# A change to a kernel

A Trainium2 kernel in raw Bass. Each change is traced through the code before it is run; then its result is given, and at the end why.

## The inputs

From the reference program:

~~~python
kernel_name = 'mk_perceiver_d1_seqx_r8_c9f770'
~~~

The reference program's inputs, by name, type and shape:

~~~text
x: float32 [4, 128, 128]
ctx_1024: float32 [4, 2048, 128]
L0_xattn_rel_pos_emb: float32 [32, 16]
L0_xattn_sa_norm_g: float32 [6, 128]
L0_xattn_sa_wq: float32 [6, 128, 1024]
L0_xattn_sa_wkv: float32 [6, 128, 128]
L0_xattn_sa_wo: float32 [6, 1024, 128]
L0_xattn_sa_out_g: float32 [6, 128]
L0_xattn_sa_null_kv: float32 [6, 2, 64]
L0_xattn_ca_norm_g: float32 [6, 128]
L0_xattn_ca_wq: float32 [6, 128, 1024]
L0_xattn_ca_wkv: float32 [6, 128, 128]
L0_xattn_ca_wo: float32 [6, 1024, 128]
L0_xattn_ca_out_g: float32 [6, 128]
L0_xattn_ca_null_kv: float32 [6, 2, 64]
L0_xattn_ff_norm_g: float32 [6, 128]
L0_xattn_ff_w1: float32 [6, 128, 1024]
L0_xattn_ff_w2: float32 [6, 512, 128]
L0_xattn_final_g: float32 [128]
L0_xattn_proj_w: float32 [128, 128]
L0_attn_ln_w: float32 [128]
L0_attn_ln_b: float32 [128]
L0_attn_wq: float32 [16, 128, 8]
L0_attn_wk: float32 [16, 128, 8]
L0_attn_wv: float32 [16, 128, 8]
L0_attn_wo: float32 [128, 128]
L0_ffn_wf: float32 [128, 128]
L0_ffn_uf: float32 [128, 128]
L0_ffn_bf: float32 [128]
L0_ffn_wi: float32 [128, 128]
L0_ffn_ui: float32 [128, 128]
L0_ffn_bi: float32 [128]
L0_ffn_wc: float32 [128, 128]
L0_ffn_uc: float32 [128, 128]
L0_ffn_bc: float32 [128]
L0_ffn_wo: float32 [128, 128]
L0_ffn_uo: float32 [128, 128]
L0_ffn_bo: float32 [128]
L0_ffn_in_c: float32 [128]
~~~

## The kernel

This version passes the check below. Parts that the changes do not touch are left out, as marked.

~~~python
from contextlib import ExitStack
import concourse.bass as bass
from concourse import mybir
ALU = mybir.AluOpType
# ... lines 5 to 10 stand in the diff
M = 2048
KT_N = M // 128
FF = 512
NBUCK = 32
EPS = 1e-5
GH = 4
NG = H // GH
QCOL = GH * N
UNIT = 1024.0
SIM_SCALE = 16.0 / (UNIT * UNIT)
RUNS = L * B
# ... lines 22 to 28 stand in the diff
C_FINAL, C_LNW, C_LNB, C_BF, C_BI, C_BC, C_INC = range(7)
class Links:
    def __init__(self, eng, sem, base):
        self.eng, self.sem, self.base, self.k = eng, sem, base, 0
    def __call__(self, ins):
        self.k += 1
        ins.then_inc(self.sem, 1)
        self.eng.wait_ge(self.sem, self.base + self.k)
def build(nc, x, ctxT, wpack, gcols, gout, null_k, null_v, tail_w, tail_cols, bo, emb,
          c_pack, out):
    with ExitStack() as ctx:
        def sb(name, shape, dt=F32):
            return ctx.enter_context(nc.sbuf_tensor(name, shape, dt))
# ... lines 42 to 44 left out
        def sem(name):
            if name not in sems:
                sems[name] = ctx.enter_context(nc.semaphore(name))
            return sems[name]
        def dram(name, shape):
            return nc.dram_tensor(name, shape, F32, kind="Internal").ap()
        psS = psum("psS", [128, SLOTS, 512])
        psO = psum("psO", [128, 2, 512])
        psA = psum("psA", [128, 512])
        psL = psum("psL", [128, 2, 512])
# ... lines 55 to 62 left out
        sinT = C[:, 544:576]
        hmask = C[:, 576:592]
        ident16 = sb("ident16", [128, 128], F16)
        emb_sb = sb("emb_sb", [NBUCK, H])
# ... lines 67 to 75 stand in the diff
        x_in = sb("x_in", [128, B, D])
        xs = sb("xs", [128, B, D])
        class Rows:
            def __init__(self, tag):
# ... lines 80 to 87 left out
        front = Rows("front")
        back = Rows("back")
# ... lines 90 to 100 left out
        QT = sb("QT", [128, 2, H * N], F16)
        KTs = sb("KTs", [128, 2, 128], F16)
        Vs = sb("Vs", [128, 128])
        ctx_sb = sb("ctx_sb", [128, M])
        kraw = sb("kraw", [128, KT_N, DH])
        ksq = sb("ksq", [128, KT_N, DH])
# ... lines 107 to 113 stand in the diff
        nks = sb("nks", [2 * L, 3, DH], F16)
        NKC = sb("NKC", [128, 2, 2 * L], F16)
        nkcs = sb("nkcs", [128, 2], F16)
        nkc = sb("nkc", [128, 2, 2], F16)
        rows_sb = sb("rows_sb", [33, H * N])
        E0 = rows_sb[0:1, :]
        NV = rows_sb[32:33, 0:2 * L * 128].rearrange("p (l d) -> p l d", d=128)
        nvs = sb("nvs", [1, 128])
# ... lines 122 to 143 stand in the diff
        block = ctx.enter_context(nc.Block())
        FRONT_LINKS, BACK_LINKS = 18, 11
# ... lines 146 to 176 stand in the diff
            def window(core, back, front):
                for s in range(STEPS_ALL):
                    if core is not None and core_step is not None:
                        core_step(s, *core)
                    for name in plan.get(s, ()):
                        part = {"b": back, "f": front, "e": core}[name[0]]
                        if part is not None:
                            stages[name](*part)
            window(None, None, (0, 0))
            window((0, 0), None, (1, 1))
            with eng.Fori(0, (RUNS - 2) // 2) as k:
                window((k * 2 + 1, 1), (k * 2, 0), (k * 2 + 2, 0))
                window((k * 2 + 2, 0), (k * 2 + 1, 1), (k * 2 + 3, 1))
            window((RUNS - 1, 1), (RUNS - 2, 0), None)
            window(None, (RUNS - 1, 1), None)
        @block.sync
        def _(sp):
            for dst, src in ((C[:], c_pack), (emb_sb[:], emb), (gcol[:], gcols), (nk[:], null_k),
# ... lines 195 to 202 stand in the diff
            sp.dma_start(bias0, ET[0:H, 384:512]).then_inc(sem("bias_out"), 16)
            sp.wait_ge(sem("bias_out"), 48)
            for i in range(2):
                sp.dma_start(toeplitz[i].rearrange("p (h n) -> p h n", n=N),
# ... lines 207 to 228 stand in the diff
            sp.wait_ge(sem("out"), 16 * B)
        @block.gpsimd
        def _(pool):
            nc.gpsimd.memset(neghalf[:], -0.5).then_inc(sem("pool_consts"), 1)
            nc.gpsimd.memset(Vs[:, DH:128], 1.0).then_inc(sem("pool_consts"), 1)
# ... lines 234 to 239 left out
                nc.gpsimd.tensor_tensor(out_, in_, neghalf[0:out_.shape[0], 0:width], ALU.pow).then_inc(sem(done), 1)
            power(rn[0:12, 0:1], ssc[0:12, 0:1], 1, "null_ss", 1, "null_rn")
            pool.wait_ge(sem("ET_exp"), 4)
# ... lines 243 to 249 stand in the diff
                return lambda n, par: power(rows.rstd[:], rows.ve[:], 1, tag + "_var", n + 1, tag + "_rstd")
            def head_power(tag, width):
                return lambda n, par: power(rn[:, 0:width], ssc[:, 0:width], width, tag + "_ss", n + 1, tag + "_rn")
            drive(pool, PLAN_POOL, {
                "f_sa": row_power(front, "sa"), "f_sa_q": head_power("sa", 17), "f_out": row_power(front, "sao"),
# ... lines 255 to 261 left out
        def _(dve):
            nc_v = nc.vector
            def layernorm(link, rows, tag, n, src, dst):
# ... lines 265 to 267 left out
                nc_v.tensor_scalar(rows.ve[:], rows.mv[:, 1:2], EPS, None, ALU.add).then_inc(sem(tag + "_var"), 1)
# ... lines 269 to 276 left out
            nc_v.tensor_scalar(ssc[0:12, 0:1], ss[0:12, 0:1], 1e-24, 1.0 / (UNIT * UNIT), ALU.max, ALU.mult).then_inc(sem("null_ss"), 1)
# ... lines 278 to 281 left out
            nc_v.tensor_tensor(nks[:, 1, :], nkn[:], nks[:, 0, :], ALU.subtract).then_inc(sem("null_split"), 1)
            dve.wait_ge(sem("null_T"), 1)
            nc_v.tensor_copy(NKC[:], psLh[0][:, 0:2, 0:2 * L]).then_inc(sem("NKC"), 1)
# ... lines 285 to 288 left out
            src, dst = 512, 640
            shift = 1
            while shift < N:
# ... lines 292 to 294 left out
                src, dst = dst, src
                shift *= 2
            nc_v.tensor_copy(ET[0:H, 256:384], ET[0:H, src:src + N]).then_inc(sem("bias_ready"), 1)
            nc_v.tensor_tensor(ET[0:H, 384:512], ET[0:H, 128:256], ET[0:H, src:src + N], ALU.subtract).then_inc(sem("bias_ready"), 1)
            for g in range(4):
                dve.wait_ge(sem("flip_mm"), g + 1)
                dve.wait_ge(sem("bias_in"), 64)
                nc_v.tensor_tensor(ET[:, g * 512:(g + 1) * 512], psFour[g],
                                   rowmax[:, g * 512:(g + 1) * 512], ALU.subtract).then_inc(sem("ET_sub"), 1)
            dve.wait_ge(sem("x_in"), 16)
            dve.wait_ge(sem("pool_consts"), POOL_CONSTS)
# ... lines 306 to 313 stand in the diff
            def norms(tag, heads):
                def stage(n, par):
                    dve.wait_ge(sem(tag + "_sq"), n + 1)
                    links["front"](nc_v.tensor_reduce(ss[:, 0:heads], qsq[:, 0:heads, :], AX_X, ALU.add))
                    nc_v.tensor_tensor(ssc[:, 0:heads], ss[:, 0:heads], tiny[:, 0:heads], ALU.max).then_inc(sem(tag + "_ss"), 1)
                return stage
            def split(tag, heads):
                def stage(n, par):
                    dve.wait_ge(sem(tag + "_rn"), n + 1)
                    nc_v.tensor_tensor(qn[:, 0:heads, :], qraw[:, 0:heads, :],
                                       rn[:, 0:heads].unsqueeze(2).broadcast_to([128, heads, DH]), ALU.mult).then_inc(sem(tag + "_qn"), 1)
# ... lines 325 to 334 stand in the diff
            def turned(rows, tag, k, src):
                def stage(n, par):
# ... lines 337 to 353 stand in the diff
                link(nc_v.tensor_scalar(front.x[:], xs[:, n % B, :], 1.0, None, ALU.mult))
                link(nc_v.tensor_scalar(nkcs[:], NKC[:, :, n // B], 1.0, None, ALU.mult))
                link(nc_v.tensor_scalar(nvs[:], NV[:, n // B, :], 1.0, None, ALU.mult))
                link(nc_v.tensor_scalar(nkc[:, par], NKC[:, :, n // B + L], 1.0, None, ALU.mult))
                nc_v.tensor_scalar(nv[:, par], NV[:, n // B + L, :], 1.0, None, ALU.mult).then_inc(sem("null_ready"), 1)
            def f_rot(n, par):
# ... lines 360 to 366 left out
                links["front"](nc_v.tensor_tensor(pb[:, :, :, 1], pairs[:, :, :, 0], sinb[:, :, :, 1], ALU.mult))
                nc_v.tensor_tensor(first, rota, rotb, ALU.add).then_inc(sem("sa_rot"), 1)
            def f_KT_sa(n, par):
                dve.wait_ge(sem("sa_kT"), n + 1)
                nc_v.tensor_copy(KTs[:], psLh[0][:, 0:2, :]).then_inc(sem("sa_KT"), 1)
            def weigh(g, null):
                def stage(n, par):
                    if null:
                        dve.wait_ge(sem("sa_nexp"), n * NG + g + 1)
                        nc_v.tensor_tensor(Psn[:, g % 2, :], Psn[:, g % 2, :], E0[:, g * QCOL:(g + 1) * QCOL], ALU.mult).then_inc(sem("sa_np"), 1)
                    else:
                        dve.wait_ge(sem("sa_exp"), n * NG + g + 1)
# ... lines 379 to 393 stand in the diff
                links["front"](nc_v.tensor_reduce(ss[:, 0:16], ksq[:], AX_X, ALU.add))
                nc_v.tensor_scalar(ssc[:, 0:16], ss[:, 0:16], 1e-24 / (UNIT * UNIT), None, ALU.max).then_inc(sem("kv_ss"), 1)
            def f_ksplit(n, par):
                dve.wait_ge(sem("kv_rn"), n + 1)
                nc_v.tensor_tensor(kn[:], kraw[:], rn[:, 0:16].unsqueeze(2).broadcast_to([128, 16, DH]), ALU.mult).then_inc(sem("kv_kn"), 1)
                dve.wait_ge(sem("kv_hi"), n + 1)
                nc_v.tensor_tensor(ks[:, :, 1, :], kn[:], ks[:, :, 0, :], ALU.subtract).then_inc(sem("kv_lo"), 1)
            def f_KT(part):
                def stage(n, par):
                    dve.wait_ge(sem("kv_T"), n * 4 + 2 * part + 2)
                    ins = nc_v.tensor_copy(KT[:, par, part, 1024:2048], psLh[1].rearrange("p t c -> p (t c)"))
                    ins.then_inc(sem("kv_KT_v"), 1)
                    if part == 1:
                        assert links["front"].k == FRONT_LINKS, links["front"].k
                return stage
            def b_out(n, par):
# ... lines 410 to 416 stand in the diff
                dve.wait_ge(sem("ff_exp"), n + 1)
                link(nc_v.tensor_scalar(eg1[:], eg[:], 1.0, None, ALU.add))
                link(nc_v.reciprocal(hu[:], eg1[:]))
                nc_v.tensor_tensor(eg1[:], psA[:], hu[:], ALU.mult).then_inc(sem("ff_silu"), 1)
            def b_act(n, par):
                dve.wait_ge(sem("ff_up"), n + 1)
                nc_v.tensor_tensor(hu[:], psA[:], eg1[:], ALU.mult).then_inc(sem("ff_act"), 1)
            def b_end(n, par):
                dve.wait_ge(sem("ff_w2"), n + 1)
                links["back"](nc_v.tensor_tensor(xs[:, n % B, :], back.x[:], psA[:, 0:D], ALU.add))
                assert links["back"].k == BACK_LINKS, links["back"].k
            stages = {
                "f_begin": f_begin, "f_norm_sa": lambda n, par: norm_rows(links["front"], front, "sa", n),
                "f_xnT_sa": turned(front, "sa", 0, psL[:, 0, 0:128]), "f_rot": f_rot, "f_ss_sa": norms("sa", 17),
                "f_split_sa": split("sa", 17), "f_KT_sa": f_KT_sa, "f_out": f_out,
                "f_xnT_ca": turned(front, "ca", 1, psL[:, 0, 0:128]), "f_ss_ca": norms("ca", 16),
                "f_split_ca": split("ca", 16), "f_kss": f_kss, "f_ksplit": f_ksplit,
                "b_out": b_out, "b_xnT": turned(back, "ff", 2, psA[:, 0:128]), "b_silu": b_silu, "b_act": b_act, "b_end": b_end,
            }
# ... lines 436 to 447 stand in the diff
                link(nc_v.tensor_reduce(ss[:, 0:1], front.x[:], AX_X, ALU.max))
                link(nc_v.reciprocal(ssc[:, 0:1], ss[:, 0:1]))
                link(nc_v.tensor_scalar(front.x[:], front.x[:], ssc[:, 0:1], None, ALU.mult))
                layernorm(link, front, "fin", b, front.x[:], front.xn[:]).then_inc(sem("fin_xn"), 1)
                dve.wait_ge(sem("fin_xT"), b + 1)
                dve.wait_ge(sem("tail_in"), 48)
                nc_v.tensor_scalar(front.xnT[:], psA[:, 0:128], TC[:, C_FINAL:C_FINAL + 1], None, ALU.mult).then_inc(sem("fin_xnT"), 1)
# ... lines 455 to 457 left out
                layernorm(link, front, "y2", b, yb, front.xn[:]).then_inc(sem("y2_xn"), 1)
                link(nc_v.tensor_tensor(front.x[:], front.x[:], yb, ALU.add))
                dve.wait_ge(sem("y2_xT"), b + 1)
                nc_v.tensor_scalar(front.xnT[:], psA[:, 0:128], TC[:, C_LNW:C_LNW + 1], TC[:, C_LNB:C_LNB + 1], ALU.mult, ALU.add).then_inc(sem("y2_xnT"), 1)
# ... lines 462 to 465 left out
                nc_v.tensor_tensor(tkm, tk.unsqueeze(1).broadcast_to([128, H, N]),
                                   hmask.unsqueeze(2).broadcast_to([128, H, N]), ALU.mult).then_inc(sem("t_km"), 1)
                dve.wait_ge(sem("t_s"), b + 1)
                for c in range(4):
                    ins = nc_v.scalar_tensor_tensor(out=ts[:, 4 * c:4 * c + 4, :], in0=psFour[c].rearrange("p (h t) -> p h t", t=N),
# ... lines 471 to 474 left out
                nc_v.tensor_tensor(ts, ts, ss[:, 0:H].unsqueeze(2).broadcast_to([128, H, N]), ALU.subtract).then_inc(sem("t_sub"), 1)
# ... lines 476 to 478 left out
                for c in range(2, 4):
                    dve.wait_ge(sem("t_pT"), b * 4 + c + 1)
                    nc_v.tensor_copy(tkm[:, 4 * c:4 * c + 4, :].rearrange("p h t -> p (h t)"), psFour[c]).then_inc(sem("t_pT_v"), 1)
                dve.wait_ge(sem("t_pv"), b + 1)
                nc_v.tensor_tensor(front.xn[:].rearrange("p (h e) -> p h e", e=8), psA[:, 0:128].rearrange("p (h e) -> p h e", e=8),
                                   rn[:, 0:H].unsqueeze(2).broadcast_to([128, H, 8]), ALU.mult).then_inc(sem("t_o"), 1)
                dve.wait_ge(sem("t_oT"), b + 1)
                nc_v.tensor_copy(front.xnT[:], psL[:, 0, 0:128]).then_inc(sem("t_oT_sb"), 1)
# ... lines 487 to 489 left out
                layernorm(link, front, "z", b, front.x[:], front.xn[:]).then_inc(sem("z_xn"), 1)
# ... lines 491 to 494 left out
            nc_v.tensor_copy(cT, TC[:, C_INC:C_INC + 1].broadcast_to([128, 128])).then_inc(sem("c_ready"), 1)
            for t in range(B):
# ... lines 497 to 501 left out
                nc_v.tensor_tensor(cT, cf, ig, ALU.add).then_inc(sem("c_ready"), 1)
            for t in range(B):
                dve.wait_ge(sem("y_tanh"), t + 1)
                nc_v.tensor_tensor(x_in[:, t, :], x_in[:, t, :], hy[:, t, :], ALU.add).then_inc(sem("y_ready"), 1)
        @block.scalar
        def _(act):
            nc_a = nc.scalar
            act.wait_ge(sem("bias_in"), 64)
            nc_a.activation(E0, E0, ACT.Exp).then_inc(sem("E0_ready"), 1)
            for g in range(4):
                act.wait_ge(sem("ET_sub"), g + 1)
# ... lines 513 to 525 stand in the diff
                    if heads == 17:
                        nc_a.activation(ks_self[:, 128:192], qn[:, 16, :], ACT.Copy)
                    nc_a.activation(qs[:, 0:heads, 0, :], qn[:, 0:heads, :], ACT.Copy).then_inc(sem(tag + "_hi"), 1)
                return stage
            def queries(tag):
                def stage(n, par):
                    dst = QTs[:] if tag == "sa" else QT[:, par]
                    for i in range(2):
                        act.wait_ge(sem(tag + "_qT"), n * 2 + i + 1)
                        nc_a.activation(dst[:, i * 1024:(i + 1) * 1024], psLh[i].rearrange("p t c -> p (t c)"), ACT.Copy).then_inc(sem(tag + "_QT"), 1)
# ... lines 536 to 538 left out
            def f_raw_sa(n, par):
                act.wait_ge(sem("sa_proj"), n * 3 + 1)
                nc_a.activation(qraw[:, 16, :], psL[:, 1, 0:DH], ACT.Copy)
                nc_a.activation(Vs[:, 0:DH], psL[:, 1, DH:128], ACT.Copy).then_inc(sem("sa_raw"), 1)
                act.wait_ge(sem("sa_proj"), n * 3 + 2)
                raw(0, psL[:, 0, :]).then_inc(sem("sa_raw"), 1)
            def f_raw_sa2(n, par):
                act.wait_ge(sem("sa_proj"), n * 3 + 3)
                raw(1, psL[:, 1, :]).then_inc(sem("sa_raw"), 1)
            def f_raw_ca(n, par):
                for i in range(2):
                    act.wait_ge(sem("ca_proj"), n * 2 + i + 1)
                    raw(i, psL[:, i, :]).then_inc(sem("ca_raw"), 1)
            def f_sq_sa(n, par):
                act.wait_ge(sem("sa_rot"), n + 1)
                nc_a.activation(qsq[:], qraw[:], ACT.Square, scale=1.0 / UNIT).then_inc(sem("sa_sq"), 1)
            def f_sq_ca(n, par):
                act.wait_ge(sem("ca_raw"), n * 2 + 2)
                nc_a.activation(qsq[:, 0:16, :], qraw[:, 0:16, :], ACT.Square, scale=1.0 / UNIT).then_inc(sem("ca_sq"), 1)
            def self_exp(g, null):
                def stage(n, par):
                    if null:
                        act.wait_ge(sem("sa_nqk"), n * NG + g + 1)
# ... lines 562 to 568 left out
                    act.wait_ge(sem("kv_v"), n * 4 + t + 1)
# ... lines 570 to 572 left out
            def f_ksq(n, par):
                act.wait_ge(sem("kv_raw"), n * 4 + 4)
                nc_a.activation(ksq[:], kraw[:], ACT.Square, scale=1.0 / UNIT).then_inc(sem("kv_sq"), 1)
            def f_khi(n, par):
                act.wait_ge(sem("kv_kn"), n + 1)
                for a in (0, 2):
                    ins = nc_a.activation(ks[:, :, a, :], kn[:], ACT.Copy)
# ... lines 580 to 585 left out
            def b_exp(n, par):
                act.wait_ge(sem("ff_gate"), n + 1)
                nc_a.activation(eg[:], psA[:], ACT.Exp, scale=-1.0).then_inc(sem("ff_exp"), 1)
            def b_hT(n, par):
                act.wait_ge(sem("ff_hT"), n + 1)
                nc_a.activation(hT[:], psA[:], ACT.Copy).then_inc(sem("ff_hT_sb"), 1)
            stages = {
# ... lines 593 to 620 left out
        def _(pe):
            mm = nc.tensor.matmul
# ... lines 623 to 625 left out
            for i in range(2):
                ins = nc.tensor.transpose(psLh[0][:, i, 0:2 * L], nks[:, i:i + 2].rearrange("p a d -> p (a d)"), ident16[0:2 * L, 0:2 * L])
            ins.then_inc(sem("null_T"), 1)
            mm(psL[0:H, 1, 0:N], emb_sb[:], onehot, start=True, stop=True).then_inc(sem("bias_mm"), 1)
            pe.wait_ge(sem("bias_in"), 64)
            for g in range(4):
                mm(psFour[g], flip, toeplitz[g // 2][:, (g % 2) * 512:(g % 2) * 512 + 512], start=True, stop=True).then_inc(sem("flip_mm"), 1)
            def turn_x(rows, tag, bank, n):
                pe.wait_ge(sem(tag + "_xn"), n + 1)
                nc.tensor.transpose(bank[:, 0:128], rows.xn[:], ident).then_inc(sem(tag + "_xT"), 1)
            def turn_q(tag):
                def stage(n, par):
                    pe.wait_ge(sem(tag + "_lo"), n + 1)
                    for i in range(2):
                        for h in range(8):
                            ins = nc.tensor.transpose(psLh[i][:, h, :], qs[:, 8 * i + h].rearrange("p a d -> p (a d)"), ident16[:])
                        ins.then_inc(sem(tag + "_qT"), 1)
                return stage
            def scores(bank, rows, keys, q):
                for part in range(2):
                    ins = mm(bank[0:rows, :], keys[part], q, start=(part == 0), stop=(part == 1))
                return ins
            def core_step(s, n, par):
                base = n * STEPS
                if s == 0:
                    pe.wait_ge(sem("ca_QT"), n * 2 + 2)
                    pe.wait_ge(sem("kv_KT_a"), n * 2 + 2)
                    pe.wait_ge(sem("kv_KT_v"), n * 2 + 2)
                    pe.wait_ge(sem("null_ready"), n + 1)
                    pe.wait_ge(sem("kv_v"), n * 4 + 4)
                if s < STEPS:
                    g, j = s // CA_N, s % CA_N
                    if s >= SLOTS:
                        pe.wait_ge(sem("ca_exp"), base + s - SLOTS + 1)
                    null = j == CA_N - 1
                    keys = [nkc[:, par, p:p + 1] if null else KT[:, par, p, 128 * j:128 * j + 128] for p in range(2)]
                    scores(psS[:, s % SLOTS, :], 1 if null else 128, keys, QT[:, par, g * QCOL:(g + 1) * QCOL]).then_inc(sem("ca_qk"), 1)
                s2 = s - AHEAD
# ... lines 664 to 686 stand in the diff
                    ins = nc.tensor.transpose(psLh[0][:, i, :], ks_self[:, DH * i:DH * i + 128], ident16[:])
                ins.then_inc(sem("sa_kT"), 1)
            def self_key(g):
                def stage(n, par):
# ... lines 691 to 697 stand in the diff
                def stage(n, par):
                    pe.wait_ge(sem("null_ready"), n + 1)
                    pe.wait_ge(sem("sa_exp"), n * NG + g + 1)
                    scores(psL[:, g % 2, :], 1, [nkcs[:, p:p + 1] for p in range(2)], QTs[:, g * QCOL:(g + 1) * QCOL]).then_inc(sem("sa_nqk"), 1)
                return stage
            def self_sum(g):
                def stage(n, par):
                    pe.wait_ge(sem("sa_p"), n * NG + g + 1)
                    pe.wait_ge(sem("sa_np"), n * NG + g + 1)
                    mm(psL[:, g % 2, :], Vs[:], Ps[:, g % 2, :], start=True, stop=False)
                    mm(psL[:, g % 2, :], nvs[:], Psn[:, g % 2, :], start=False, stop=True).then_inc(sem("sa_pv"), 1)
# ... lines 709 to 723 stand in the diff
                    if t >= 2:
                        pe.wait_ge(sem("kv_raw"), n * 4 + t - 1)
                    else:
                        pe.wait_ge(sem("ca_raw"), n * 2 + 2)
# ... lines 728 to 734 stand in the diff
                pe.wait_ge(sem("kv_raw"), n * 4 + 4)
                turn_q("ca")(n, par)
            def f_turn_k(part):
                def stage(n, par):
                    pe.wait_ge(sem("kv_lo"), n + 1)
                    for i in range(2):
# ... lines 741 to 744 left out
                        for t in range(8):
                            ins = nc.tensor.transpose(psLh[i][:, t, :], ks[:, 8 * i + t, part:part + 2, :].rearrange("p a d -> p (a d)"), ident16[:])
                        ins.then_inc(sem("kv_T"), 1)
# ... lines 748 to 757 stand in the diff
                    ins = nc.tensor.transpose(psA[:, c * 128:(c + 1) * 128], hu[:, c * 128:(c + 1) * 128], ident)
                ins.then_inc(sem("ff_hT"), 1)
# ... lines 760 to 766 stand in the diff
                "f_turn_sa": lambda n, par: turn_x(front, "sa", psL[:, 0, :], n), "f_proj_sa": f_proj_sa, "f_proj_sa2": f_proj_sa2,
                "f_turn_q_sa": turn_q("sa"), "f_turn_k_sa": f_turn_k_sa,
                "f_wo": project_out(psL[:, 0, :], oTs, "sa", "sao_wo", W_SAO),
                "f_turn_ca": lambda n, par: turn_x(front, "ca", psL[:, 0, :], n), "f_proj_ca": f_proj_ca, "f_turn_q_ca": f_turn_q_ca,
                "b_wo": project_out(psA[:], oT, "ca", "cao_wo", W_CAO),
# ... lines 772 to 782 left out
            def tail_w(k):
                return TW[:, k, :]
            pe.wait_ge(sem("tail_in"), 48)
            with pe.Fori(0, B) as b:
                turn_x(front, "fin", psA[:], b)
                pe.wait_ge(sem("fin_xnT"), b + 1)
                mm(psL[:, 0, 0:D], front.xnT[:], tail_w(T_PROJ), start=True, stop=True).then_inc(sem("fin_proj"), 1)
# ... lines 790 to 793 left out
                mm(psL[:, 0, 256:384], front.xnT[:], tail_w(T_V), start=True, stop=True).then_inc(sem("t_qkv"), 1)
                pe.wait_ge(sem("t_km"), b + 1)
                for c in range(4):
                    ins = mm(psFour[c], tq, tkm[:, 4 * c:4 * c + 4, :].rearrange("p h t -> p (h t)"), start=True, stop=True)
                ins.then_inc(sem("t_s"), 1)
                pe.wait_ge(sem("t_exp"), b + 1)
                for c in range(4):
                    for h in range(4 * c, 4 * c + 4):
                        ins = nc.tensor.transpose(psFour[c][:, (h % 4) * 128:(h % 4) * 128 + 128], ts[:, h, :], ident)
# ... lines 803 to 805 left out
                for h in range(H):
                    ins = mm(psA[:, 8 * h:8 * h + 8], tkm[:, h, :], tv[:, 8 * h:8 * h + 8], start=True, stop=True)
# ... lines 808 to 814 left out
            for t in range(B):
# ... lines 816 to 818 left out
                for k, (w, u) in enumerate(((T_WF, T_UF), (T_WI, T_UI), (T_WC, T_UC))):
                    mm(psA[:, 128 * k:128 * k + 128], tail_w(w), zT[:, t, :], start=True, stop=False)
                    ins = mm(psA[:, 128 * k:128 * k + 128], tail_w(u), cT, start=False, stop=True)
# ... lines 822 to 844 left out
def kernel(**inputs):
# ... lines 846 to 852 left out
    def rows(w, c):
# ... lines 854 to 881 left out
~~~

## The check

Each version is built for the chip and then run in the instruction-level simulator with its race detector on. The run must end, and the outputs must be finite and agree with the reference within bounds. A version can fail by a data race, a semaphore race, a deadlock, NaN or inf, wrong values, a read of memory that it has not written, or a refusal by the build. The simulator fills memory that was never written with NaN and refuses most reads of bytes that still belong to an earlier tile. The race detector takes semaphore waits and drains, with what follows from them, as order. Queue order serves between TensorE's matmuls and transposes, except in the row-tile case below; on another engine it does not order a compute instruction's write after an earlier compute instruction's read, whatever the distance. It also counts as data races, when nothing orders them, two engines on one PSUM bank and 32-partition quadrant, reads included; two matmuls from different row tiles of one tiling mode into one bank and quadrant; and two Pool instructions in which different Q7 cores both read or both write the same 16 partitions, the cores being counted from each operand's start partition. A wait on an engine's compute instruction covers its earlier compute instructions. Most reads of SBUF or PSUM bytes last written under another tensor's name are refused, padding included.

## Change 1, to the kernel above

~~~diff
--- before.py
+++ after.py
@@ -5,6 +5,7 @@
 ACT = mybir.ActivationFunctionType
 F32 = mybir.dt.float32
 F16 = mybir.dt.float16
+F32R = mybir.dt.float32r
 AX_X = mybir.AxisListType.X
 L, B, N, D = 6, 4, 128, 128
 H, DH, ROT = 16, 64, 32
@@ -22,7 +23,8 @@
 CA_N = KT_N + 1
 SLOTS = 3
 PSLOTS = 4
-AHEAD = 2
+HSLOTS = 5
+AHEAD = 4
 W_SAQ, W_SAKV, W_SAO, W_CAQ, W_CAKV, W_CAO, W_FF1, W_FF2, W_END = 0, 1024, 1152, 2176, 3200, 3328, 4352, 5376, 5888
 T_PROJ, T_Q, T_K, T_V, T_O, T_WF, T_WI, T_WC, T_UF, T_UI, T_UC, T_WO, T_UO = range(13)
 C_END = 592
@@ -67,9 +69,10 @@
         neghalf = sb("neghalf", [128, 17])
         tiny = sb("tiny", [128, 17])
         gcol = sb("gcol", [128, L, 3])
-        gout_b = sb("gout_b", [128, L, 2, D])
-        W = sb("W", [128, 2, W_END])
-        TW = sb("TW", [128, 13, 128])
+        W = sb("W", [128, W_END])
+        TW = W[:, 0:13 * 128].rearrange("p (k n) -> p k n", n=128)
+        gsa = sb("gsa", [128, D])
+        gca = sb("gca", [128, D])
         TC = sb("TC", [128, 7])
         bo_row = sb("bo_row", [1, 128])
         ones = sb("ones", [1, 128])
@@ -107,7 +110,7 @@
         kn = ksq
         ks = sb("ks", [128, KT_N, 3, DH], F16)
         KT = sb("KT", [128, 2, 2, M], F16)
-        V = sb("V", [128, 2, KT_N, 128])
+        V = sb("V", [128, 2, 2, KT_N, 128], F32R)
         nk = sb("nk", [2 * L, DH])
         nksq = sb("nksq", [2 * L, DH])
         nkn = sb("nkn", [2 * L, DH])
@@ -122,22 +125,24 @@
         nv = sb("nv", [1, 2, 128])
         ET = sb("ET", [128, H * N])
         P = sb("P", [128, PSLOTS, QCOL])
-        rden = sb("rden", [64, QCOL])
+        PH = sb("PH", [128, HSLOTS, QCOL], F32R)
+        PL = sb("PL", [128, HSLOTS, QCOL], F32R)
+        rden = sb("rden", [64, 2, N])
         oT = sb("oT", [128, H // 2, N])
         Ps = sb("Ps", [128, 2, QCOL])
         Psn = sb("Psn", [1, 2, QCOL])
-        rdens = sb("rdens", [64, QCOL])
+        rdens = sb("rdens", [64, 2, N])
         oTs = sb("oTs", [128, H // 2, N])
-        eg = sb("eg", [128, FF])
         eg1 = sb("eg1", [128, FF])
         hu = sb("hu", [128, FF])
         hT = sb("hT", [128, FF])
-        yb, tq, tk, tv, cT, cf, ig, fT, iT, gT = (W[:, 0, 128 * k:128 * k + 128] for k in range(10))
-        zT, hy = (W[:, 0, 1280 + 512 * k:1792 + 512 * k].rearrange("p (b d) -> p b d", d=D) for k in range(2))
-        ts = V[:, 0]
-        tkm = V[:, 1]
+        eg = hT
+        yb, tq, tk, tv, cT, cf, ig, fT, iT, gT = (W[:, W_CAO + 128 * k:W_CAO + 128 * k + 128] for k in range(10))
+        zT, hy = (W[:, W_FF1 + 512 + 512 * k:W_FF1 + 1024 + 512 * k].rearrange("p (b d) -> p b d", d=D) for k in range(2))
+        ts = ctx_sb[:].rearrange("p (h t) -> p h t", t=N)
+        tkm = ET[:].rearrange("p (h t) -> p h t", t=N)
         toeplitz = [kraw[:].rearrange("p a d -> p (a d)"), ksq[:].rearrange("p a d -> p (a d)")]
-        rowmax = V[:, 0].rearrange("p a b -> p (a b)")
+        rowmax = ctx_sb[:]
         biasW = dram("biasW", [H, 256])
         biasM = dram("biasM", [H, N])
         bias0 = dram("bias0", [H, N])
@@ -146,31 +151,37 @@
         POOL_CONSTS = 5
         TAIL_LINKS = 25
         STEPS = NG * CA_N
+        TILES = NG * KT_N
+        def tile(s):
+            return s // CA_N * KT_N + s % CA_N
         PLAN_PE = {
-            5: ["f_turn_sa"], 6: ["f_proj_sa"], 7: ["f_proj_sa2"], 8: ["b_wo"], 13: ["b_turn"], 14: ["f_turn_q_sa"],
-            15: ["f_turn_k_sa"], 16: ["b_gate"], 18: ["f_sk0"], 19: ["f_sk1"], 20: ["f_sn0"], 21: ["f_sn1"],
-            22: ["f_sv0"], 23: ["f_sv1"], 24: ["b_up"], 28: ["b_turn_h"], 29: ["f_sk2"], 30: ["f_sk3"],
-            31: ["f_sn2", "b_down"], 32: ["f_sn3"], 33: ["f_sv2"], 34: ["f_sv3"], 40: ["f_wo"], 44: ["f_turn_ca"],
-            45: ["f_proj_ca"], 47: ["f_kv0"], 48: ["f_kv1"], 50: ["f_kv2"], 51: ["f_kv3"], 55: ["f_turn_q_ca"],
-            61: ["f_turn_k0"], 63: ["f_turn_k1"],
+            5: ["f_turn_sa"], 6: ["f_proj_sa"], 7: ["f_proj_sa2"], 9: ["b_wo"], 14: ["b_turn"], 15: ["f_turn_q_sa"],
+            16: ["f_turn_k_sa"], 18: ["b_gate"], 19: ["f_sk0"], 20: ["f_sk1"], 21: ["f_sn0"], 22: ["f_sn1"],
+            23: ["f_sv0"], 24: ["f_sv1"], 25: ["b_up"], 29: ["b_turn_h"], 31: ["f_sk2", "b_down"], 32: ["f_sk3"],
+            33: ["f_sn2"], 34: ["f_sn3"], 35: ["f_sv2"], 36: ["f_sv3"], 42: ["f_wo"], 46: ["f_turn_ca"],
+            47: ["f_proj_ca"], 49: ["f_kv0"], 50: ["f_kv1"], 52: ["f_kv2"], 53: ["f_kv3"], 57: ["f_turn_q_ca"],
+            64: ["f_turn_k0"], 66: ["f_turn_k1"],
         }
         PLAN_ACT = {
-            7: ["f_raw_sa"], 8: ["f_raw_sa2"], 10: ["f_sq_sa"], 13: ["f_hi_sa"], 15: ["f_QT_sa"], 17: ["b_exp"],
-            19: ["f_se0"], 20: ["f_se1"], 21: ["f_sne0"], 22: ["f_sne1"], 29: ["b_hT"], 30: ["f_se2"], 31: ["f_se3"],
-            32: ["f_sne2"], 33: ["f_sne3"], 46: ["f_raw_ca"], 47: ["f_sq_ca"], 48: ["f_kraw0"], 49: ["f_kraw1"],
-            50: ["f_hi_ca"], 51: ["f_kraw2"], 52: ["f_kraw3"], 53: ["f_ksq"], 56: ["f_QT_ca"], 58: ["f_khi"],
-            62: ["f_KT0"], 64: ["f_KT1"],
+            7: ["f_raw_sa"], 8: ["f_raw_sa2"], 11: ["f_sq_sa"], 14: ["f_hi_sa"], 16: ["f_QT_sa"], 19: ["b_exp"],
+            20: ["f_se0"], 21: ["f_se1"], 22: ["f_sne0"], 23: ["f_sne1"], 30: ["b_hT"], 32: ["f_se2"], 33: ["f_se3"],
+            34: ["f_sne2"], 35: ["f_sne3"], 48: ["f_raw_ca"], 49: ["f_sq_ca"], 50: ["f_kraw0"], 51: ["f_kraw1"],
+            52: ["f_hi_ca"], 53: ["f_kraw2"], 54: ["f_kraw3"], 55: ["f_ksq"], 58: ["f_QT_ca"], 61: ["f_khi"],
+            65: ["f_KT0"], 67: ["f_KT1"],
         }
         PLAN_DVE = {
-            3: ["f_begin", "f_norm_sa"], 6: ["f_xnT_sa"], 9: ["f_rot"], 10: ["f_ss_sa", "b_out"], 12: ["f_split_sa"],
-            14: ["b_xnT"], 16: ["f_KT_sa"], 18: ["b_silu"], 20: ["f_sp0"], 21: ["f_sp1"], 22: ["f_snp0"],
-            23: ["f_snp1"], 24: ["f_sevac0"], 25: ["b_act", "f_sevac1"], 27: ["evac0"], 31: ["f_sp2"], 32: ["f_sp3"],
-            33: ["f_snp2"], 34: ["f_snp3", "b_end"], 35: ["f_sevac2"], 36: ["f_sevac3"], 41: ["f_out"], 42: ["evac1"],
-            45: ["f_xnT_ca"], 48: ["f_V0", "f_ss_ca"], 49: ["f_V1"], 50: ["f_split_ca"], 51: ["f_V2"], 52: ["f_V3"],
-            54: ["f_kss"], 57: ["f_ksplit"], 60: ["evac2"], 62: ["f_KT0"], 64: ["f_KT1"], 70: ["evac3"],
+            0: ["b_e12"], 1: ["b_e13"], 2: ["b_e14"], 3: ["b_e15", "f_begin"], 4: ["f_norm_sa"], 6: ["f_xnT_sa"],
+            10: ["f_rot"], 11: ["f_ss_sa", "b_out"], 13: ["f_split_sa"], 15: ["b_xnT"], 17: ["f_KT_sa"],
+            20: ["b_silu"], 21: ["f_sp0"], 22: ["f_sp1"], 23: ["f_snp0"], 24: ["f_snp1"], 25: ["f_se0", "f_se1"],
+            26: ["b_act", "f_se2", "f_se3"], 27: ["f_se4", "f_se5"], 28: ["f_se6", "f_se7"], 29: ["e0"], 30: ["e1"],
+            31: ["e2"], 32: ["e3"], 33: ["f_sp2"], 34: ["f_sp3"], 35: ["f_snp2", "b_end"], 36: ["f_snp3"],
+            37: ["f_se8", "f_se9"], 38: ["f_se10", "f_se11"], 39: ["f_se12", "f_se13"], 40: ["f_se14", "f_se15"],
+            43: ["f_out"], 44: ["e4"], 45: ["e5"], 46: ["e6"], 47: ["f_xnT_ca", "e7"], 50: ["f_V0", "f_ss_ca"],
+            51: ["f_V1"], 52: ["f_split_ca"], 53: ["f_V2"], 54: ["f_V3"], 56: ["f_kss", "e8"], 57: ["e9"], 58: ["e10"],
+            59: ["e11"], 60: ["f_ksplit"], 65: ["f_KT0"], 67: ["f_KT1"],
         }
         PLAN_POOL = {
-            3: ["f_sa"], 10: ["f_sa_q", "b_out", "b_ff"], 41: ["f_out", "f_ca"], 48: ["f_ca_q"], 54: ["f_kv"],
+            4: ["f_sa"], 11: ["f_sa_q", "b_out", "b_ff"], 43: ["f_out", "f_ca"], 50: ["f_ca_q"], 56: ["f_kv"],
         }
         STEPS_ALL = STEPS + AHEAD + 1
         def drive(eng, plan, stages, core_step=None):
@@ -195,8 +206,14 @@
                              (NV[:, :, 0:DH], null_v)):
                 sp.dma_start(dst, src).then_inc(sem("consts_in"), 16)
             sp.dma_start(x_in[:], x.rearrange("b p d -> p b d")).then_inc(sem("x_in"), 16)
-            sp.dma_start(gout_b[:], bass.AP(gout.tensor, 0, [[0, 128], [1, L * 2 * D]])).then_inc(sem("gout_in"), 16)
-            sp.dma_start(W[:, 0, :], wpack[0]).then_inc(sem("w_in"), 16)
+            def front_weights(l):
+                sp.dma_start(W[:, 0:W_CAO], wpack[l, :, 0:W_CAO]).then_inc(sem("w_front"), 16)
+                sp.dma_start(gsa[:], gout[l, 0].partition_broadcast(128)).then_inc(sem("w_front"), 16)
+            def back_weights(l):
+                sp.dma_start(W[:, W_CAO:W_END], wpack[l, :, W_CAO:W_END]).then_inc(sem("w_back"), 16)
+                sp.dma_start(gca[:], gout[l, 1].partition_broadcast(128)).then_inc(sem("w_back"), 16)
+            front_weights(0)
+            back_weights(0)
             sp.wait_ge(sem("bias_ready"), 2)
             sp.dma_start(biasW, ET[0:H, 0:256]).then_inc(sem("bias_out"), 16)
             sp.dma_start(biasM, ET[0:H, 256:384]).then_inc(sem("bias_out"), 16)
@@ -207,22 +224,25 @@
                              bass.AP(biasW.tensor, 256 * (H // 2) * i, [[1, 128], [256, H // 2], [1, N]])).then_inc(sem("bias_in"), 16)
             sp.dma_start(rowmax, bass.AP(biasM.tensor, 0, [[0, 128], [1, H * N]])).then_inc(sem("bias_in"), 16)
             sp.dma_start(E0, bass.AP(bias0.tensor, 0, [[0, 1], [1, H * N]])).then_inc(sem("bias_in"), 16)
-            sp.dma_start(W[:, 1, :], wpack[1]).then_inc(sem("w_in"), 16)
-            sp.dma_start(TW[:], tail_w).then_inc(sem("tail_in"), 16)
             sp.dma_start(TC[:], tail_cols).then_inc(sem("tail_in"), 16)
             sp.dma_start(bo_row[:], bo).then_inc(sem("tail_in"), 16)
+            sp.wait_ge(sem("ET_sub"), 4)
             sp.dma_start(ctx_sb[:], ctxT[0]).then_inc(sem("ctx_in"), 16)
             def context(n):
                 sp.wait_ge(sem("kv_proj"), n * 4)
                 sp.dma_start(ctx_sb[:], ctxT[n % B]).then_inc(sem("ctx_in"), 16)
-            context(1)
-            with sp.Fori(0, L - 2) as l:
-                for b in range(2, B + 2):
-                    context(l * B + b)
-                sp.wait_ge(sem("ff_w2"), (l + 1) * B)
-                sp.dma_start(W[:, l % 2, :], wpack[l + 2]).then_inc(sem("w_in"), 16)
-            with sp.Fori((L - 2) * B + 2, RUNS) as n:
+            for n in range(1, B):
                 context(n)
+            with sp.Fori(1, L) as l:
+                context(l * B)
+                front_weights(l)
+                context(l * B + 1)
+                sp.wait_ge(sem("ff_w2"), l * B)
+                back_weights(l)
+                context(l * B + 2)
+                context(l * B + 3)
+            sp.wait_ge(sem("kv_proj"), RUNS * 4)
+            sp.dma_start(TW, tail_w).then_inc(sem("tail_in"), 16)
             for b in range(B):
                 sp.wait_ge(sem("y_ready"), b + 1)
                 sp.dma_start(out[b], x_in[:, b, :]).then_inc(sem("out"), 16)
@@ -243,7 +263,8 @@
             nc.gpsimd.affine_select(out=ET[:].rearrange("p (h i) -> p h i", h=H), in_=ET[:].rearrange("p (h i) -> p h i", h=H),
                                     compare_op=ALU.is_ge, fill=0.0, base=0, pattern=[[0, H], [1, N]],
                                     channel_multiplier=-1).then_inc(sem("ET_ready"), 1)
-            nc.gpsimd.memset(V[:, :, :, DH:128], 1.0).then_inc(sem("V_ones"), 1)
+            for k in range(2):
+                nc.gpsimd.memset(V[:, :, k, :, DH:128].bitcast(F32), 1.0 - k).then_inc(sem("V_ones"), 1)
             for b in range(B):
                 power(front.rstd[:], front.ve[:], 1, "in_var", b + 1, "in_rstd")
             def row_power(rows, tag):
@@ -306,8 +327,7 @@
             for b in range(B):
                 setup(layernorm(setup, front, "in", b, x_in[:, b, :], xs[:, b, :]))
             dve.wait_ge(sem("ET_ready"), 1)
-            dve.wait_ge(sem("V_ones"), 1)
-            dve.wait_ge(sem("gout_in"), 16)
+            dve.wait_ge(sem("V_ones"), 2)
             links = {}
             def begin(which, n, per):
                 links[which] = Links(dve, sem("dve_" + which), n * per)
@@ -325,10 +345,10 @@
                     dve.wait_ge(sem(tag + "_hi"), n + 1)
                     nc_v.tensor_tensor(qs[:, 0:heads, 1, :], qn[:, 0:heads, :], qs[:, 0:heads, 0, :], ALU.subtract).then_inc(sem(tag + "_lo"), 1)
                 return stage
-            def out_norm(link, rows, tag, n, src, kind):
+            def out_norm(link, rows, tag, n, src, gain):
                 dve.wait_ge(sem(tag + "_wo"), n + 1)
                 link(layernorm(link, rows, tag, n, src, rows.xn[:]))
-                link(nc_v.tensor_tensor(rows.xn[:], rows.xn[:], gout_b[:, n // B, kind, :], ALU.mult))
+                link(nc_v.tensor_tensor(rows.xn[:], rows.xn[:], gain[:], ALU.mult))
                 link(nc_v.tensor_tensor(rows.x[:], rows.x[:], rows.xn[:], ALU.add))
             def norm_rows(link, rows, tag, n):
                 layernorm(link, rows, tag, n, rows.x[:], rows.xn[:]).then_inc(sem(tag + "_xn"), 1)
@@ -337,17 +357,21 @@
                     dve.wait_ge(sem(tag + "_xT"), n + 1)
                     nc_v.tensor_scalar(rows.xnT[:], src, gcol[:, n // B, k:k + 1], None, ALU.mult).then_inc(sem(tag + "_xnT"), 1)
                 return stage
-            def evacuate(tag, n, g, bank, rd, dst, pv_at):
+            def evacuate(tag, n, h, bank, rd, dst, pv_at):
                 dve.wait_ge(sem(tag + "_pv"), pv_at)
-                if g > 0:
-                    dve.wait_ge(sem(tag + "_o"), (n * NG + g) * 2)
-                nc_v.reciprocal(rd[:], bank[64:128, :]).then_inc(sem(tag + "_rden"), 1)
-                dve.wait_ge(sem(tag + "_rden"), n * NG + g + 1)
-                o4 = bank[0:64, :].rearrange("p (c t n) -> p c t n", t=2, n=N)
-                r4 = rd[:].rearrange("p (c t n) -> p c t n", t=2, n=N)
-                for par in range(2):
-                    nc_v.tensor_tensor(dst[64 * par:64 * par + 64, 2 * g:2 * g + 2, :], o4[:, :, par, :], r4[:, :, par, :],
-                                       ALU.mult).then_inc(sem(tag + "_o"), 1)
+                cols = slice((h % GH) * N, (h % GH + 1) * N)
+                if h >= 2:
+                    dve.wait_ge(sem(tag + "_o"), n * H + h - 1)
+                nc_v.reciprocal(rd[:, h % 2, :], bank[64:128, cols]).then_inc(sem(tag + "_rden"), 1)
+                dve.wait_ge(sem(tag + "_rden"), n * H + h + 1)
+                half = 64 * (h % 2)
+                nc_v.tensor_tensor(dst[half:half + 64, h // 2, :], bank[0:64, cols], rd[:, h % 2, :], ALU.mult).then_inc(sem(tag + "_o"), 1)
+            def core_step(s, n, par):
+                t = s - 2
+                if not 0 <= t < STEPS or t % CA_N == CA_N - 1:
+                    return
+                dve.wait_ge(sem("p_hi"), n * TILES + tile(t) + 1)
+                nc_v.tensor_tensor(PL[:, t % HSLOTS, :], P[:, t % PSLOTS, :], PH[:, t % HSLOTS, :], ALU.subtract).then_inc(sem("p_lo"), 1)
             def f_begin(n, par):
                 begin("front", n, FRONT_LINKS)
                 link = links["front"]
@@ -379,15 +403,18 @@
                         nc_v.tensor_tensor(Ps[:, g % 2, :], Ps[:, g % 2, :], ET[:, g * QCOL:(g + 1) * QCOL], ALU.mult).then_inc(sem("sa_p"), 1)
                 return stage
             def f_out(n, par):
-                out_norm(links["front"], front, "sao", n, psL[:, 0, 0:D], 0)
+                out_norm(links["front"], front, "sao", n, psL[:, 0, 0:D], gsa)
                 link = links["front"]
                 link(nc_v.tensor_scalar(xs[:, n % B, :], front.x[:], 1.0, None, ALU.mult))
                 norm_rows(link, front, "ca", n)
             def f_V(t):
                 def stage(n, par):
                     dve.wait_ge(sem("kv_proj"), n * 4 + t + 1)
-                    nc_v.tensor_copy(V[:, par, 4 * t:4 * t + 4, 0:DH],
-                                     psL[:, t % 2, :].rearrange("p (a c) -> p a c", c=128)[:, :, DH:128]).then_inc(sem("kv_v"), 1)
+                    v = psL[:, t % 2, :].rearrange("p (a c) -> p a c", c=128)[:, :, DH:128]
+                    high = V[:, par, 0, 4 * t:4 * t + 4, 0:DH]
+                    nc_v.tensor_copy(high, v).then_inc(sem("kv_vh"), 1)
+                    dve.wait_ge(sem("kv_vh"), n * 4 + t + 1)
+                    nc_v.tensor_tensor(V[:, par, 1, 4 * t:4 * t + 4, 0:DH], v, high, ALU.subtract).then_inc(sem("kv_v"), 1)
                 return stage
             def f_kss(n, par):
                 dve.wait_ge(sem("kv_sq"), n + 1)
@@ -410,7 +437,7 @@
                 begin("back", n, BACK_LINKS)
                 link = links["back"]
                 link(nc_v.tensor_scalar(back.x[:], xs[:, n % B, :], 1.0, None, ALU.mult))
-                out_norm(link, back, "cao", n, psA[:, 0:D], 1)
+                out_norm(link, back, "cao", n, psA[:, 0:D], gca)
                 norm_rows(link, back, "ff", n)
             def b_silu(n, par):
                 link = links["back"]
@@ -436,12 +463,14 @@
             for g in range(NG):
                 stages[f"f_sp{g}"] = weigh(g, False)
                 stages[f"f_snp{g}"] = weigh(g, True)
-                stages[f"f_sevac{g}"] = lambda n, par, g=g: evacuate("sa", n, g, psL[:, g % 2, :], rdens, oTs, n * NG + g + 1)
-                stages[f"evac{g}"] = lambda n, par, g=g: evacuate("ca", n, g, psO[:, g % 2, :], rden, oT, (n * NG + g + 1) * CA_N)
                 stages[f"f_V{g}"] = f_V(g)
             for part in range(2):
                 stages[f"f_KT{part}"] = f_KT(part)
-            drive(dve, PLAN_DVE, stages)
+            for h in range(H):
+                stages[f"f_se{h}"] = lambda n, par, h=h: evacuate("sa", n, h, psL[:, h // GH % 2, :], rdens, oTs, n * NG + h // GH + 1)
+                stages[f"b_e{h}" if h >= H - GH else f"e{h}"] = lambda n, par, h=h: evacuate(
+                    "ca", n, h, psO[:, h // GH % 2, :], rden, oT, (n * NG + h // GH + 1) * CA_N)
+            drive(dve, PLAN_DVE, stages, core_step)
             with dve.Fori(0, B) as b:
                 link = Links(dve, sem("dve_tail"), b * TAIL_LINKS)
                 link(nc_v.tensor_scalar(front.x[:], xs[:, b, :], 1.0, None, ALU.mult))
@@ -513,13 +542,22 @@
                 nc_a.activation(ET[:, g * 512:(g + 1) * 512], ET[:, g * 512:(g + 1) * 512], ACT.Exp).then_inc(sem("ET_exp"), 1)
             act.wait_ge(sem("E0_ready"), 1)
             def core_step(s, n, par):
-                if s >= STEPS:
-                    return
-                rows = 1 if s % CA_N == CA_N - 1 else 128
-                act.wait_ge(sem("ca_qk"), n * STEPS + s + 1)
-                if s >= PSLOTS:
-                    act.wait_ge(sem("ca_pv"), n * STEPS + s - PSLOTS + 1)
-                nc_a.activation(P[0:rows, s % PSLOTS, :], psS[0:rows, s % SLOTS, :], ACT.Exp, scale=SIM_SCALE).then_inc(sem("ca_exp"), 1)
+                if s < STEPS:
+                    rows = 1 if s % CA_N == CA_N - 1 else 128
+                    act.wait_ge(sem("ca_qk"), n * STEPS + s + 1)
+                    if s >= PSLOTS:
+                        old = s - PSLOTS
+                        if old % CA_N == CA_N - 1:
+                            act.wait_ge(sem("ca_pv"), n * STEPS + old + 1)
+                        else:
+                            act.wait_ge(sem("p_lo"), n * TILES + tile(old) + 1)
+                    nc_a.activation(P[0:rows, s % PSLOTS, :], psS[0:rows, s % SLOTS, :], ACT.Exp, scale=SIM_SCALE).then_inc(sem("ca_exp"), 1)
+                t = s - 1
+                if 0 <= t < STEPS and t % CA_N < CA_N - 1:
+                    act.wait_ge(sem("ca_exp"), n * STEPS + t + 1)
+                    if t >= HSLOTS:
+                        act.wait_ge(sem("ca_pv"), n * STEPS + t - HSLOTS + 1)
+                    nc_a.activation(PH[:, t % HSLOTS, :], P[:, t % PSLOTS, :], ACT.Copy).then_inc(sem("p_hi"), 1)
             def halves(tag, heads):
                 def stage(n, par):
                     act.wait_ge(sem(tag + "_qn"), n + 1)
@@ -664,23 +702,27 @@
                 if 0 <= s2 < STEPS:
                     g, j = s2 // CA_N, s2 % CA_N
                     if j == 0 and (g >= 2 or not isinstance(n, int) or n > 0):
-                        pe.wait_ge(sem("ca_o"), n * NG * 2 + 2 * (g - 1))
-                    pe.wait_ge(sem("ca_exp"), base + s2 + 1)
+                        pe.wait_ge(sem("ca_o"), n * H + GH * (g - 1))
                     if j < CA_N - 1:
-                        ins = mm(psO[:, g % 2, :], V[:, par, j, :], P[:, s2 % PSLOTS, :], start=(j == 0), stop=False)
+                        pe.wait_ge(sem("p_hi"), n * TILES + tile(s2) + 1)
+                        mm(psO[:, g % 2, :], V[:, par, 0, j, :], PH[:, s2 % HSLOTS, :], start=(j == 0), stop=False)
+                        mm(psO[:, g % 2, :], V[:, par, 1, j, :], PH[:, s2 % HSLOTS, :], start=False, stop=False)
+                        pe.wait_ge(sem("p_lo"), n * TILES + tile(s2) + 1)
+                        ins = mm(psO[:, g % 2, :], V[:, par, 0, j, :], PL[:, s2 % HSLOTS, :], start=False, stop=False)
                     else:
+                        pe.wait_ge(sem("ca_exp"), base + s2 + 1)
                         ins = mm(psO[:, g % 2, :], nv[:, par], P[0:1, s2 % PSLOTS, :], start=False, stop=True)
                     ins.then_inc(sem("ca_pv"), 1)
-            def weights(n, a, b):
-                return W[:, (n // B) % 2, a:b]
+            def weights(a, b):
+                return W[:, a:b]
             def f_proj_sa(n, par):
-                pe.wait_ge(sem("w_in"), (n // B + 1) * 16)
+                pe.wait_ge(sem("w_front"), (n // B + 1) * 32)
                 pe.wait_ge(sem("sa_xnT"), n + 1)
-                mm(psL[:, 1, 0:128], front.xnT[:], weights(n, W_SAKV, W_SAKV + 128), start=True, stop=True).then_inc(sem("sa_proj"), 1)
-                mm(psL[:, 0, :], front.xnT[:], weights(n, W_SAQ, W_SAQ + 512), start=True, stop=True).then_inc(sem("sa_proj"), 1)
+                mm(psL[:, 1, 0:128], front.xnT[:], weights(W_SAKV, W_SAKV + 128), start=True, stop=True).then_inc(sem("sa_proj"), 1)
+                mm(psL[:, 0, :], front.xnT[:], weights(W_SAQ, W_SAQ + 512), start=True, stop=True).then_inc(sem("sa_proj"), 1)
             def f_proj_sa2(n, par):
                 pe.wait_ge(sem("sa_raw"), n * 3 + 1)
-                mm(psL[:, 1, :], front.xnT[:], weights(n, W_SAQ + 512, W_SAQ + 1024), start=True, stop=True).then_inc(sem("sa_proj"), 1)
+                mm(psL[:, 1, :], front.xnT[:], weights(W_SAQ + 512, W_SAQ + 1024), start=True, stop=True).then_inc(sem("sa_proj"), 1)
             def f_turn_k_sa(n, par):
                 pe.wait_ge(sem("sa_QT"), n * 2 + 1)
                 for i in range(2):
@@ -691,7 +733,7 @@
                     pe.wait_ge(sem("sa_QT"), n * 2 + 2)
                     pe.wait_ge(sem("sa_KT"), n + 1)
                     if g >= 2:
-                        pe.wait_ge(sem("sa_o"), n * NG * 2 + 2 * (g - 1))
+                        pe.wait_ge(sem("sa_o"), n * H + GH * (g - 1))
                     scores(psL[:, g % 2, :], 128, [KTs[:, p, :] for p in range(2)], QTs[:, g * QCOL:(g + 1) * QCOL]).then_inc(sem("sa_qk"), 1)
                 return stage
             def self_null(g):
@@ -709,15 +751,17 @@
                 return stage
             def project_out(bank, o, tag, done, w):
                 def stage(n, par):
-                    pe.wait_ge(sem(tag + "_o"), n * NG * 2 + 2 * NG)
+                    if tag == "ca":
+                        pe.wait_ge(sem("w_back"), (n // B + 1) * 32)
+                    pe.wait_ge(sem(tag + "_o"), (n + 1) * H)
                     for c in range(H // 2):
-                        ins = mm(bank[:, 0:D], o[:, c, :], weights(n, w + c * D, w + (c + 1) * D), start=(c == 0), stop=(c == H // 2 - 1))
+                        ins = mm(bank[:, 0:D], o[:, c, :], weights(w + c * D, w + (c + 1) * D), start=(c == 0), stop=(c == H // 2 - 1))
                     ins.then_inc(sem(done), 1)
                 return stage
             def f_proj_ca(n, par):
                 pe.wait_ge(sem("ca_xnT"), n + 1)
                 for i in range(2):
-                    mm(psL[:, i, :], front.xnT[:], weights(n, W_CAQ + 512 * i, W_CAQ + 512 * i + 512), start=True, stop=True).then_inc(sem("ca_proj"), 1)
+                    mm(psL[:, i, :], front.xnT[:], weights(W_CAQ + 512 * i, W_CAQ + 512 * i + 512), start=True, stop=True).then_inc(sem("ca_proj"), 1)
             def f_kv(t):
                 def stage(n, par):
                     pe.wait_ge(sem("ctx_in"), n * 16 + 16)
@@ -728,7 +772,7 @@
                     for a in range(4):
                         k = 4 * t + a
                         ins = mm(psL[:, t % 2, a * 128:(a + 1) * 128], ctx_sb[:, k * 128:(k + 1) * 128],
-                                 weights(n, W_CAKV, W_CAKV + 128), start=True, stop=True)
+                                 weights(W_CAKV, W_CAKV + 128), start=True, stop=True)
                     ins.then_inc(sem("kv_proj"), 1)
                 return stage
             def f_turn_q_ca(n, par):
@@ -748,10 +792,10 @@
                 return stage
             def b_gate(n, par):
                 pe.wait_ge(sem("ff_xnT"), n + 1)
-                mm(psA[:], back.xnT[:], weights(n, W_FF1 + 512, W_FF1 + 1024), start=True, stop=True).then_inc(sem("ff_gate"), 1)
+                mm(psA[:], back.xnT[:], weights(W_FF1 + 512, W_FF1 + 1024), start=True, stop=True).then_inc(sem("ff_gate"), 1)
             def b_up(n, par):
                 pe.wait_ge(sem("ff_silu"), n + 1)
-                mm(psA[:], back.xnT[:], weights(n, W_FF1, W_FF1 + 512), start=True, stop=True).then_inc(sem("ff_up"), 1)
+                mm(psA[:], back.xnT[:], weights(W_FF1, W_FF1 + 512), start=True, stop=True).then_inc(sem("ff_up"), 1)
             def b_turn_h(n, par):
                 pe.wait_ge(sem("ff_act"), n + 1)
                 for c in range(4):
@@ -760,7 +804,7 @@
             def b_down(n, par):
                 pe.wait_ge(sem("ff_hT_sb"), n + 1)
                 for c in range(4):
-                    ins = mm(psA[:, 0:D], hT[:, c * 128:(c + 1) * 128], weights(n, W_FF2 + c * D, W_FF2 + (c + 1) * D),
+                    ins = mm(psA[:, 0:D], hT[:, c * 128:(c + 1) * 128], weights(W_FF2 + c * D, W_FF2 + (c + 1) * D),
                              start=(c == 0), stop=(c == 3))
                 ins.then_inc(sem("ff_w2"), 1)
             stages = {
~~~

### Trace

1. Hunks in order.
 - Constants: `F32R`, `HSLOTS = 5`, `AHEAD = 4`.
 - Buffers: `W` becomes single `[128, 5888]`, `TW` a view of its columns 0:1664, and `gsa`/`gca` replace `gout_b`. `V` gains a hi/lo axis in F32R. `PH`, `PL` are new, `rden`/`rdens` become `[64, 2, N]`, and `eg = hT`. The tail scratch moves to `W`, `ctx_sb`, `ET`; `rowmax = ctx_sb[:]`.
 - Plans: all four change; `TILES = 64`, `tile(s)`.
 - SP: `front_weights`/`back_weights` on `w_front`/`w_back`, a new context loop, and a late `TW` load.
 - Pool: two `V_ones` memsets.
 - DVE: per-head `evacuate`, a `core_step` making `PL`, and a split `f_V` with `kv_vh`.
 - ACT: waits on `p_lo`, and `PH` with `p_hi`.
 - PE: three F32R matmuls per tile, `ca_o`/`sa_o` counted in heads, new weight waits.

2. Space, bytes per partition. `gout_b` −6144, `W` −23552, `TW` −6656, `gsa`+`gca` +1024, `V` +16384, `PH`+`PL` +20480, `rden`+`rdens` −2048, `eg` −2048. The net is −2560, so it shrinks from a version that fits.

3. Front weights: can `front_weights(l)` overwrite columns still in use? It follows `context(l * B)`, whose wait is `kv_proj >= 4*l*B`. For l=1 that is 16, so runs 0..3 have projected all keys. PE reads of SAQ, SAKV, SAO, CAQ and CAKV come before that last `f_kv` on PE, and the Trainium skill (TensorE page) has matmuls completing in program order. `gsa` is read in `f_out`, followed by a link wait, `ca_xn`, `ca_xnT`, `ca_proj`, `ca_raw`, then `f_kv`. Run 4 waits `w_front >= 64`: two DMAs of 16 per layer, and the second pair cannot start before the first was consumed. Closed for all l up to 5.

4. Back weights: `sp.wait_ge(sem("ff_w2"), l * B)` follows `b_down` of run l*B−1, and `gca` was read in that run's `b_out`, before `ff_xn`. Does SP block contexts? `context(5)` is issued before the ff_w2 wait for 4. That wait is met in the window with back 3, front 5, at PE step 31, and the next `context(6)` needs `kv_proj` 24, reached at step 53. Run 4's `b_wo` waits `w_back >= 64` one window later. No cycle. Contexts number 1+3+5·4 = 24.

5. `TW` load: it waits `kv_proj` 96, then writes columns 0:1664, whose last readers precede it on PE. `tail_in` still totals 48 (`TC`, `bo_row`, `TW`). Scratch `yb..gT` is 3328:4608, `zT`, `hy` are 4864:5888, disjoint from `TW`; DVE has waited for the last `ff_w2` in `b_end`. `rowmax` in `ctx_sb` is read by four `ET_sub` subtractions, and SP waits `ET_sub` 4 before the first context load. `ET` as `tkm`: the last DVE read signals `sa_p`, PE waits for it, and DVE waits `sa_pv`, so the later write is ordered. `eg = hT`: ACT rewrites it after `ff_hT`, which follows `ff_silu`; the next `b_exp` follows `ff_gate`, behind `b_down` on PE. Closed.

6. `P` slots. Step s=4 overwrites slot 0: old=0, not null, so ACT waits `p_lo >= 1`. DVE had waited `p_hi` for it, so ACT's own earlier read is covered as well. At s=20, old=16 is null and the wait is `ca_pv` 17. At s=21, old=17, tile = 16, `p_lo` 17: correct, since 16 tiles precede it. Last tile t=66: tile = 3·16+15 = 63, count 64 = `TILES`. For s<4 in a new run, ACT waits `ca_qk` of the new run, and that PE matmul follows all old `ca_pv`, which themselves waited on `p_lo`. Closed.

7. `PH`/`PL` slots. t=5 takes slot 0; ACT waits `ca_pv` value t−5+1 = 1, completion of tile 0's third matmul, which had waited `p_lo`. So both PE reads and DVE's read of `PH` are over. DVE writes `PL` after `p_hi` of the same t, which carries that order. Run boundary: the first `PH` write follows `ca_exp` and so `ca_qk` of the new run, behind the old `ca_pv`. Closed.

8. Deadlock through depth. DVE at step s has done lo(s−2). ACT at s+2 needs lo(s−2), and PE at s+2 needs lo(s−2); so a DVE stage may wait for a stage up to s+2. `f_split_sa` at 13 needs `sa_hi`, ACT 14: reachable. `f_ksplit` at 60 needs `kv_hi`, ACT 61: reachable. ACT's copy at step s needs pv(s−6), PE step s−2. Stages: `f_proj_sa` (PE 6) on DVE 6, which waits PE 5; `f_sv0` (PE 23) on DVE 23, on ACT 22; `f_sk2` (31) on `sa_o` +4, DVE 26; `f_wo` (42) on DVE 40; `f_kv3` (53) on ACT 51; `f_turn_k0` (64) on DVE 60. `e0` at 29 needs pv(16) at PE 20; `e4` at 44 needs pv(33) at PE 37; `e8` at 56 needs pv(50) at PE 54. PE group 2 at s=38 needs `e3` (32), and group 3 at s=55 needs `e7` (47). No cycle.

9. `ca_o` counts: `n * H + GH * (g - 1)`. g=0 needs the previous run's 12 heads (bank 0 last held g=2); g=1 needs all 16, done by `b_e12..15` at DVE 0..3, which need only the finished previous core. g=2 needs 4, g=3 needs 8. `rd[:, h % 2, :]` reuse: head h waits `n*H + h − 1`, head h−2's multiply. For h<2 the prior run's reads are covered through `project_out` and the `cao_wo`/`sao_wo` waits. `oT` rewritten at `e0` lies after `b_wo`, already waited in `b_out`. Head mapping h//2, h%2 equals the old 2g+c, t.

10. `f_V`: the high copy, wait `kv_vh`, then the subtraction reads one PSUM operand and one SBUF operand; the skill's PSUM page permits at most one PSUM tensor input. ACT's `f_kraw` waits `kv_v`, so the bank is not shared. `V[:, par]` was last read by the core of two runs back, waited in `b_e12`. The ones columns are 1.0 high and 0.0 low, written through a 4-byte bitcast, and DVE waits `V_ones` 2; PE inherits that from `kv_v`.

11. Arithmetic: Vh·PH + Vl·PH + Vh·PL leaves only Vl·PL out, a second-order term; the denominator gets PH+PL. One `start` at j=0, and the null term ends the group in float32. Every row of `PH` comes from a full 128-row exp, so no NaN. Could the build object to F32R bytes written by a float32 memset, or to a float32 matmul closing an F32R group? The Trainium skill does not say; both operands of each F32R matmul do have that dtype, and their computed producers write F32R. `gout[l, 0]` needs an `[L, 2, D]` shape, whose host line is left out.

12. Weighing: no order, count or cycle fault was found. The riskiest new access is DVE's write of `PL` slot t%5 over PE's read, closed by `act.wait_ge(sem("ca_pv"), n * STEPS + t - HSLOTS + 1)` ahead of `p_hi`. What remains is a build objection around F32R. The forecast is a pass.

Verdict before the run: it passes the check (chance of passing: 79 in 100).

### Result

The version passed the check.

## Why change 1 passed

A near version read memory that it had not written, or went out of bounds:

~~~text
RuntimeError: Attempt to read data for sbuf tensor P (id: 63) accessed memory that's uninitialized
~~~

From that version to this one:

~~~diff
--- before.py
+++ after.py
@@ -368,8 +368,9 @@
                 nc_v.tensor_tensor(dst[half:half + 64, h // 2, :], bank[0:64, cols], rd[:, h % 2, :], ALU.mult).then_inc(sem(tag + "_o"), 1)
             def core_step(s, n, par):
-                if s >= STEPS or s % CA_N == CA_N - 1:
+                t = s - 2
+                if not 0 <= t < STEPS or t % CA_N == CA_N - 1:
                     return
-                dve.wait_ge(sem("ca_hi"), n * TILES + tile(s) + 1)
-                nc_v.tensor_tensor(PL[:, s % HSLOTS, :], P[:, s % PSLOTS, :], PH[:, s % HSLOTS, :], ALU.subtract).then_inc(sem("ca_lo"), 1)
+                dve.wait_ge(sem("p_hi"), n * TILES + tile(t) + 1)
+                nc_v.tensor_tensor(PL[:, t % HSLOTS, :], P[:, t % PSLOTS, :], PH[:, t % HSLOTS, :], ALU.subtract).then_inc(sem("p_lo"), 1)
             def f_begin(n, par):
                 begin("front", n, FRONT_LINKS)
@@ -550,5 +551,5 @@
                             act.wait_ge(sem("ca_pv"), n * STEPS + old + 1)
                         else:
-                            act.wait_ge(sem("ca_lo"), n * TILES + tile(old) + 1)
+                            act.wait_ge(sem("p_lo"), n * TILES + tile(old) + 1)
                     nc_a.activation(P[0:rows, s % PSLOTS, :], psS[0:rows, s % SLOTS, :], ACT.Exp, scale=SIM_SCALE).then_inc(sem("ca_exp"), 1)
                 t = s - 1
@@ -557,5 +558,5 @@
                     if t >= HSLOTS:
                         act.wait_ge(sem("ca_pv"), n * STEPS + t - HSLOTS + 1)
-                    nc_a.activation(PH[:, t % HSLOTS, :], P[:, t % PSLOTS, :], ACT.Copy).then_inc(sem("ca_hi"), 1)
+                    nc_a.activation(PH[:, t % HSLOTS, :], P[:, t % PSLOTS, :], ACT.Copy).then_inc(sem("p_hi"), 1)
             def halves(tag, heads):
                 def stage(n, par):
@@ -704,8 +705,8 @@
                         pe.wait_ge(sem("ca_o"), n * H + GH * (g - 1))
                     if j < CA_N - 1:
-                        pe.wait_ge(sem("ca_hi"), n * TILES + tile(s2) + 1)
+                        pe.wait_ge(sem("p_hi"), n * TILES + tile(s2) + 1)
                         mm(psO[:, g % 2, :], V[:, par, 0, j, :], PH[:, s2 % HSLOTS, :], start=(j == 0), stop=False)
                         mm(psO[:, g % 2, :], V[:, par, 1, j, :], PH[:, s2 % HSLOTS, :], start=False, stop=False)
-                        pe.wait_ge(sem("ca_lo"), n * TILES + tile(s2) + 1)
+                        pe.wait_ge(sem("p_lo"), n * TILES + tile(s2) + 1)
                         ins = mm(psO[:, g % 2, :], V[:, par, 0, j, :], PL[:, s2 % HSLOTS, :], start=False, stop=False)
                     else:
~~~

The split of `P` could most easily have broken on its semaphore names. `sem(name)` returns the existing semaphore when a name repeats. For tag "ca", `halves` already increments `sem(tag + "_hi")` and `split` increments `sem(tag + "_lo")`, once per front run.

The near version used `ca_hi` for the tile copies and `ca_lo` for the tile subtractions too. In `window(None, None, (0, 0))` the front stages raise each to 1 before any core step. In the next window DVE reaches `dve.wait_ge(sem("ca_hi"), n * TILES + tile(s) + 1)` with n=0, s=0. The value needed is 1, which DVE already saw in `split`, so nothing holds the subtraction and it reads `P` slot 0 before the first exp has filled it.

The message names `P`. The reader is likely this subtraction: ACT's copy waits `ca_exp`, and so does PE's null read.

Here, in the printed lines, only the tile copies increment `p_hi` and only the tile subtractions increment `p_lo`. `dve.wait_ge(sem("p_hi"), n * TILES + tile(t) + 1)` therefore means that copy t is done, and the copy itself waited `ca_exp` at t+1. The two-step lag `t = s - 2` also differs, but is not needed to explain the message. The deciding rule, that one name is one counter, comes from the code.

On a chip. No chip run of this version is shown, and a pass in the simulator leaves that open.

The trace in hindsight. The forecast was right. Steps 6 and 7 decided it: they count `p_hi`, `p_lo` and `ca_pv` through slot reuse, and those counts recompute. One gap remains: the counts assume that only the tile copies raise `p_hi` and only the tile subtractions raise `p_lo`, and no step compared new names with those built from `tag + "_hi"` and `tag + "_lo"`, where the near version failed. The pass settles step 11's doubts about F32R at the build and the unseen shape of `gout`. Step 8's placing of `kv_hi` at ACT 61 rests partly on left-out lines.

To carry over. When a change adds semaphores to a kernel that looks them up by name and builds names from a tag, expand every tag and check that no existing stage already increments the new name.
